# A change to a kernel

A Trainium2 kernel in Tile for eight cores. Each change is traced through the code before it is run; then its result is given, and at the end why.

## The inputs

From the reference program:

~~~python
kernel_name = 'mk_adaln_ffn_d1_seqx_r4_c4f3bc'
~~~

The reference program's inputs, by name, type and shape, before any split over the cores:

~~~text
x: bfloat16 [8, 256, 512]
cond_2048: bfloat16 [8, 512]
L0_cond_W_ih: bfloat16 [512, 1536]
L0_cond_W_hh: bfloat16 [512, 1536]
L0_cond_b_ih: bfloat16 [1536]
L0_cond_b_hh: bfloat16 [1536]
L0_ffn_w_gate: bfloat16 [512, 8]
L0_ffn_w_gate_up: bfloat16 [8, 512, 512]
L0_ffn_w_down: bfloat16 [8, 256, 512]
L0_ffn_w_sh_gate_up: bfloat16 [512, 2048]
L0_ffn_w_sh_down: bfloat16 [1024, 512]
~~~

## The kernel

This version passes the check below.

~~~python
from concourse import mybir
from concourse.masks import make_identity
from concourse.replica_groups import get_cc_xor_peer_info
A = mybir.AluOpType
F = mybir.ActivationFunctionType
BF = mybir.dt.bfloat16
F16 = mybir.dt.float16
F32 = mybir.dt.float32
SWEEPS = 7
GROUP = [list(range(8))]
def input_shard_spec():
    batch = ("core_a", "core_b", "hbm")
    return {"x": (batch, None, None), "cond_2048": (batch, None)}
def kernel(tc, ins, outs):
    nc = tc.nc
    out = outs[0]
    with tc.sbuf_pool(name="sb", bufs=1) as sb, tc.sbuf_pool(name="wk", bufs=2) as wk, tc.psum_pool(name="ps", bufs=1) as ps:
        def T(shape, dt, name):
            return sb.tile(shape, dt, name=name)
        def P(i, shape, name, dt=F32):
            return ps.tile(shape, dt, name=name, tag=f"b{i}")
        xn = T([128, 2, 512], BF, "xn")
        nc.sync.dma_start(out=xn[:], in_=ins["x"][0].rearrange("(i p) d -> p i d", p=128))
        bias2 = T([2, 1536], BF, "bias2")
        cn = T([4, 128], BF, "cn")
        nc.scalar.dma_start(out=cn[:], in_=ins["cond_2048"][0].rearrange("(k p) -> k p", p=128))
        nc.scalar.dma_start(out=bias2[0:1, :], in_=ins["L0_cond_b_hh"][None, :])
        nc.scalar.dma_start(out=bias2[1:2, :], in_=ins["L0_cond_b_ih"][None, :])
        wih = [[T([128, 2, 3, 256], BF, f"wih{q}{h}") for h in range(2)] for q in range(2)]
        wih_src = ins["L0_cond_W_ih"].rearrange("(h k p) (g q c) -> q h p k g c", h=2, p=128, g=3, q=2)
        for q in range(2):
            for h in range(2):
                for k in range(2):
                    nc.sync.dma_start(out=wih[q][h][:, k], in_=wih_src[q, h, :, k])
        whh = [T([128, 1536], BF, f"whh{k}") for k in range(4)]
        for k in range(4):
            nc.sync.dma_start(out=whh[k][:], in_=ins["L0_cond_W_hh"][k * 128:(k + 1) * 128, :])
        wg = T([128, 4, 8], BF, "wg")
        nc.sync.dma_start(out=wg[:], in_=ins["L0_ffn_w_gate"].rearrange("(k p) e -> p k e", p=128))
        wsg = T([128, 4, 2048], BF, "wsg")
        nc.sync.dma_start(out=wsg[:], in_=ins["L0_ffn_w_sh_gate_up"].rearrange("(k p) f -> p k f", p=128))
        wgu = [T([128, 4, 512], BF, f"wgu{e}") for e in range(8)]
        for e in range(8):
            nc.sync.dma_start(out=wgu[e][:], in_=ins["L0_ffn_w_gate_up"][e].rearrange("(k p) f -> p k f", p=128))
        wsd = T([128, 8, 512], BF, "wsd")
        nc.sync.dma_start(out=wsd[:], in_=ins["L0_ffn_w_sh_down"].rearrange("(i p) d -> p i d", p=128))
        wd = T([128, 16, 512], BF, "wd")
        nc.sync.dma_start(out=wd[:], in_=ins["L0_ffn_w_down"].rearrange("e (i p) d -> p (e i) d", p=128))
        ident = T([128, 128], BF, "ident")
        make_identity(nc, ident[:])
        ones2 = T([2, 256], BF, "ones2")
        nc.vector.memset(ones2[:], 1.0)
        sel_i = T([2, 256], BF, "sel_i")
        nc.vector.memset(sel_i[:], 1.0)
        nc.vector.memset(sel_i[0:1, :], 0.0)
        dl = [[T([128, 260], BF, f"dl{j}_{v}") for v in range(3)] for j in range(4)]
        for j in range(4):
            for v in range(2):
                nc.gpsimd.memset(dl[j][v][:, 1:2], 0.0)
        hf = [[T([128, 256], F16, f"hf{j}_{v}") for v in range(2)] for j in range(4)]
        hS = [T([128, 260], F16, f"hS{j}") for j in range(4)]
        hT = [t[:, 2:258] for t in hS]
        iota8 = T([128, 8], F32, "iota8")
        nc.gpsimd.iota(iota8[:], pattern=[[1, 8]], base=0, channel_multiplier=0, allow_small_or_imprecise_dtypes=True)
        warm = T([128, 512], BF, "warm")
        nc.vector.memset(warm[:], 1.0)
        wp = P(0, [128, 512], "wp")
        for i in range(8):
            nc.tensor.matmul(wp[:], lhsT=warm[:, 0:128], rhs=warm[:], start=True, stop=True, skip_group_check=True)
        tr = [P(6 + i, [128, 4, 128], f"tr{i}", BF) for i in range(2)]
        xT = T([128, 4, 256], BF, "xT")
        for i in range(2):
            for k in range(4):
                nc.tensor.transpose(tr[i][:, k, :], xn[:, i, k * 128:(k + 1) * 128], ident[:])
            nc.vector.tensor_copy(out=xT[:, :, i * 128:(i + 1) * 128], in_=tr[i][:])
        trc = P(5, [128, 4], "trc", BF)
        nc.tensor.transpose(trc[:], cn[:], ident[0:4, 0:4])
        h0 = T([128, 4], F32, "h0")
        nc.vector.tensor_copy(out=h0[:], in_=trc[:])
        for j in range(4):
            nc.vector.tensor_copy(out=dl[j][2][:, 1:2], in_=h0[:, j:j + 1])
            nc.vector.tensor_copy(out=hS[j][:, 1:2], in_=h0[:, j:j + 1])
        ga = [P(2 * j, [128, 2, 256], f"ga{j}") for j in range(4)]
        gb = [P(2 * j + 1, [128, 2, 256], f"gb{j}") for j in range(4)]
        def mm(o, w, r, start=False):
            nc.tensor.matmul(o, lhsT=w, rhs=r, start=start, stop=True, skip_group_check=True)
        def col(g, j):
            return slice(g * 512 + j * 128, g * 512 + (j + 1) * 128)
        def x_gates(pa, pb, j):
            q, c = j // 2, (j % 2) * 128
            for k in range(4):
                w = wih[q][k // 2]
                mm(pa[:, 0, :], w[:, k % 2, 0, c:c + 128], xT[:, k, :], start=(k == 0))
                mm(pb[:, 1, :], w[:, k % 2, 2, c:c + 128], xT[:, k, :], start=(k == 0))
                mm(pb[:, 0, :], w[:, k % 2, 1, c:c + 128], xT[:, k, :])
            mm(pa[:, 0, :], bias2[:, col(0, j)], ones2[:])
            mm(pa[:, 1, :], bias2[0:1, col(2, j)], ones2[0:1, :])
            mm(pb[:, 1, :], bias2[:, col(2, j)], sel_i[:])
            mm(pb[:, 0, :], bias2[:, col(1, j)], ones2[:])
        def h_gates(pa, pb, j, k, hk):
            mm(pa[:, 0, :], whh[k][:, col(0, j)], hk)
            mm(pa[:, 1, :], whh[k][:, col(2, j)], hk)
            mm(pb[:, 0, :], whh[k][:, col(1, j)], hk)
        for j in range(4):
            x_gates(ga[j], gb[j], j)
        i_n = [T([128, 256], F16, f"i_n{j}") for j in range(4)]
        def cell(pa, pb, xin, j, h):
            r = wk.tile([128, 256], F16, name="r")
            nc.scalar.activation(out=r[:], in_=pa[:, 0, :], func=F.Sigmoid)
            t1 = wk.tile([128, 256], F16, name="t1")
            nc.vector.tensor_tensor(out=t1[:], in0=r[:], in1=pa[:, 1, :], op=A.mult)
            t2 = wk.tile([128, 256], F16, name="t2")
            nc.vector.tensor_tensor(out=t2[:], in0=t1[:], in1=xin, op=A.add)
            z = wk.tile([128, 256], F16, name="z")
            nc.scalar.activation(out=z[:], in_=pb[:, 0, :], func=F.Sigmoid)
            zc = wk.tile([128, 256], F16, name="zc")
            nc.scalar.activation(out=zc[:], in_=pb[:, 0, :], func=F.Sigmoid, scale=-1.0)
            n = wk.tile([128, 256], F16, name="n")
            nc.scalar.activation(out=n[:], in_=t2[:], func=F.Tanh)
            b = wk.tile([128, 256], F16, name="b")
            nc.vector.tensor_tensor(out=b[:], in0=zc[:], in1=n[:], op=A.mult)
            nc.vector.tensor_tensor_scan(out=h, data0=z[:], data1=b[:], initial=h0[:, j:j + 1], op0=A.mult, op1=A.add)
        def slot(m, j, deltas):
            for k, d in deltas:
                h_gates(ga[j], gb[j], j, k, d[:, 1:257])
            if m == 0:
                nc.scalar.activation(out=i_n[j][:], in_=gb[j][:, 1, :], func=F.Copy)
            h = hT[j] if m == SWEEPS else hf[j][m % 2][:]
            cell(ga[j], gb[j], i_n[j][:], j, h)
            d = dl[j][2] if m == 0 else dl[j][m % 2]
            if m == 0:
                nc.gpsimd.tensor_copy(out=d[:, 2:258], in_=h)
            else:
                nc.gpsimd.tensor_tensor(out=d[:, 2:258], in0=h, in1=hf[j][(m - 1) % 2][:], op=A.subtract)
            return d
        hist = []
        applied = [[-1] * 4 for _ in range(4)]
        for m in range(SWEEPS + 1):
            for j in range(4):
                s = 4 * m + j
                ds = []
                if m > 0:
                    lag = 3 if m < SWEEPS else max(1, j + 1)
                    for s2 in range(max(0, s - 8), s - lag + 1):
                        if s2 > applied[j][s2 % 4]:
                            ds.append((s2 % 4, hist[s2]))
                            applied[j][s2 % 4] = s2
                hist.append(slot(m, j, ds))
        acts = T([128, 24, 256], BF, "acts")
        def gu_w(i, k, half):
            if i < 8:
                return wsg[:, k, half * 1024 + i * 128: half * 1024 + (i + 1) * 128]
            e, ii = divmod(i - 8, 2)
            return wgu[e][:, k, half * 256 + ii * 128: half * 256 + (ii + 1) * 128]
        def pair_mm(p, i, ks):
            for k in ks:
                for half in range(2):
                    mm(p[:, half, :], gu_w(i, k, half), hT[k], start=(k == 0 and half == 0))
        def pair_act(p, i, cb):
            sg = wk.tile([128, 256], BF, name="sg", bufs=4)
            nc.scalar.activation(out=sg[:], in_=p[:, 0, :], func=F.Silu)
            if cb is not None:
                sc = wk.tile([128, 256], BF, name="sc", bufs=4)
                nc.gpsimd.tensor_tensor(out=sc[:], in0=sg[:], in1=cb, op=A.mult)
                sg = sc
            nc.vector.tensor_tensor(out=acts[:, i, :], in0=sg[:], in1=p[:, 1, :], op=A.mult)
        lgs = T([128, 2, 8], F32, "lgs")
        comb = T([128, 2, 8], BF, "comb")
        m8 = T([128, 2, 8], F32, "m8")
        ix = T([128, 2, 8], mybir.dt.uint32, "ix")
        ixf = T([128, 2, 2], F32, "ixf")
        wt = T([128, 2, 2], F32, "wt")
        df = T([128, 2], F32, "df")
        th = T([128, 2], F32, "th")
        e1 = T([128, 2, 8], F32, "e1")
        e2 = T([128, 2, 8], F32, "e2")
        cbs = T([128, 8, 256], BF, "cbs")
        def router():
            lg = P(6, [128, 2, 8], "lg")
            for i in range(2):
                for k in range(4):
                    mm(lg[:, i, :], hT[k][:, i * 128:(i + 1) * 128], wg[:, k, :], start=(i == 0 and k == 0))
            nc.vector.tensor_copy(out=lgs[:], in_=lg[:])
            for i in range(2):
                nc.vector.max(out=m8[:, i, :], in_=lgs[:, i, :])
            for i in range(2):
                nc.vector.max_index(out=ix[:, i, :], in_max=m8[:, i, :], in_values=lgs[:, i, :])
            nc.vector.tensor_tensor(out=df[:], in0=m8[:, :, 0], in1=m8[:, :, 1], op=A.subtract)
            nc.scalar.activation(out=th[:], in_=df[:], func=F.Tanh, scale=0.5)
            nc.vector.tensor_copy(out=ixf[:], in_=ix[:, :, 0:2])
            nc.vector.tensor_scalar(wt[:, :, 0], th[:], 0.5, 0.5, A.mult, A.add)
            nc.vector.tensor_scalar(wt[:, :, 1], th[:], -0.5, 0.5, A.mult, A.add)
            for i in range(2):
                nc.vector.tensor_scalar(e1[:, i, :], iota8[:], ixf[:, i, 0:1], wt[:, i, 0:1], A.is_equal, A.mult)
                nc.vector.tensor_scalar(e2[:, i, :], iota8[:], ixf[:, i, 1:2], wt[:, i, 1:2], A.is_equal, A.mult)
            nc.vector.tensor_tensor(out=comb[:], in0=e1[:], in1=e2[:], op=A.add)
        def ffn_up(extra=None):
            pr = [P(i, [128, 2, 256], f"pp{i}") for i in range(6)]
            for i in range(6):
                pair_mm(pr[i], i, (0, 1, 2))
            router()
            for i in range(6):
                pair_mm(pr[i], i, (3,))
                pair_act(pr[i], i, None)
            for i in range(6, 8):
                p = P(i % 6, [128, 2, 256], "pp")
                pair_mm(p, i, range(4))
                pair_act(p, i, None)
            for q in range(4):
                cp = P(6 + q % 2, [128, 2, 256], "cp")
                for ee in range(2):
                    for i in range(2):
                        mm(cp[:, ee, i * 128:(i + 1) * 128], comb[:, i, 2 * q + ee:2 * q + ee + 1].broadcast_to([128, 128]), ident[:], start=(ee == 0 and i == 0))
                nc.scalar.activation(out=cbs[:, 2 * q:2 * q + 2, :], in_=cp[:], func=F.Copy)
            for i in range(8, 24):
                p = P(i % 6, [128, 2, 256], "pp")
                pair_mm(p, i, range(4))
                pair_act(p, i, cbs[:, (i - 8) // 2, :])
                if i == 11 and extra is not None:
                    extra()
        ones1 = T([128, 1], BF, "ones1")
        nc.vector.memset(ones1[:], 1.0)
        nrm = T([128, 2, 2], F32, "nrm")
        okb = T([128, 2], BF, "okb")
        def squares(deltas):
            return [sq_t(src) for j in range(4) for src in (deltas[j], hT[j])]
        def sq_t(src):
            sq = wk.tile([128, 256], BF, name="sq", bufs=8)
            nc.gpsimd.tensor_tensor(out=sq[:], in0=src, in1=src, op=A.mult)
            return sq
        def unconverged(sqs, flag):
            p = P(7, [128, 2, 2], "nrmp")
            for n, sq in enumerate(sqs):
                for i in range(2):
                    mm(p[:, i, n % 2:n % 2 + 1], sq[:, i * 128:(i + 1) * 128], ones1[:], start=(n == 0 and i == 0))
            nc.vector.tensor_copy(out=nrm[:], in_=p[:])
            nc.vector.scalar_tensor_tensor(out=okb[:], in0=nrm[:, :, 0], scalar=65536.0, in1=nrm[:, :, 1], op0=A.mult, op1=A.is_le)
            cnt = P(7, [1, 1], "cnt")
            for i in range(2):
                mm(cnt[:], okb[:, i:i + 1], ones1[:], start=(i == 0))
            nc.vector.tensor_scalar(flag[:], cnt[:], -1.0, 256.0, A.mult, A.add)
        def sweep(last_h=None):
            for j in range(4):
                pa = P(2 * (j % 2), [128, 2, 256], "fa")
                pb = P(2 * (j % 2) + 1, [128, 2, 256], "fb")
                x_gates(pa, pb, j)
                for k in range(4):
                    h_gates(pa, pb, j, k, hS[k][:, 1:257])
                xin = wk.tile([128, 256], F16, name="xin")
                nc.scalar.activation(out=xin[:], in_=pb[:, 1, :], func=F.Copy)
                h = hT[j]
                if last_h is not None:
                    h = hf[j][0][:]
                cell(pa, pb, xin[:], j, h)
                if last_h is not None:
                    nc.vector.tensor_tensor(out=dl[j][0][:, 2:258], in0=h, in1=hT[j], op=A.subtract)
                    nc.vector.tensor_copy(out=hT[j], in_=h)
        pieces = [(0, 0, 512), (1, 0, 256), (1, 256, 512)]
        def down(n):
            i, a, b = pieces[n]
            o = P(6 + n % 2, [128, b - a], "od")
            for c in range(24):
                mm(o[:], acts[:, c, i * 128:(i + 1) * 128], wsd[:, c, a:b] if c < 8 else wd[:, c - 8, a:b], start=(c == 0))
            nc.vector.tensor_tensor(out=mine[n][:], in0=o[:], in1=xn[:, i, a:b], op=A.add)
        mine = [T([128, b - a], BF, f"mine{n}") for n, (i, a, b) in enumerate(pieces)]
        every = [T([128, 8, b - a], BF, f"every{n}") for n, (i, a, b) in enumerate(pieces)]
        flag = T([1, 1], mybir.dt.int32, "flag")
        flag2 = T([1, 1], mybir.dt.int32, "flag2")
        sqs = squares([hist[4 * SWEEPS + j][:, 2:258] for j in range(4)])
        ffn_up(lambda: unconverged(sqs, flag))
        down(0)
        bad = nc.values_load(flag[0:1, 0:1], min_val=0, max_val=256)
        with tc.If(bad > 0):
            with tc.For_i(0, 5, 1):
                sweep()
            sweep(last_h=True)
            unconverged(squares([dl[j][0][:, 2:258] for j in range(4)]), flag2)
            bad2 = nc.values_load(flag2[0:1, 0:1], min_val=0, max_val=256)
            with tc.If(bad2 > 0):
                with tc.For_i(0, 256, 1):
                    sweep()
            ffn_up()
            down(0)
        arrive = sum(bin(get_cc_xor_peer_info(r, r).peer_dma_mask).count("1") for r in range(1, 8))
        with tc.collective(replica_groups=GROUP, shared_outs=[e[:] for e in every], sems=len(pieces)) as cc:
            for n, (i, a, b) in enumerate(pieces):
                if n:
                    down(n)
                for arm in tc.SwitchCoreId([mybir.EngineType.Pool, mybir.EngineType.SP]):
                    rank = arm.logical % 8
                    if rank:
                        to = get_cc_xor_peer_info(arm.logical, rank, node_id_4=arm.node_id_4)
                        cc.remote_dma(every[n][:, rank, :], mine[n][:], remote_sem=cc.sems[n], pid=to.peer_pid,
                                      routing_id=to.peer_routing_id, dma_engine_mask=to.peer_dma_mask)
                    else:
                        if n == 0:
                            cc.wait_entry_barrier(synchronizes=[e[:] for e in every])
                        rows = slice(i * 128, (i + 1) * 128)
                        nc.sync.dma_start(out=out[0, rows, a:b], in_=mine[n][:])
                        cc.wait_inc(cc.sems[n], arrive, acquire=[every[n][:]])
                        nc.sync.dma_start(out=out[1:8, rows, a:b].rearrange("r p d -> p r d"), in_=every[n][:, 1:8, :])
~~~

## The check

Each version is built for the chip and then run in the instruction-level simulator with its race detector on. The run must end, and the outputs must be finite and agree with the reference within bounds. A version can fail by a data race, a semaphore race, a deadlock, NaN or inf, wrong values, a read of memory that it has not written, or a refusal by the build. The simulator fills memory that was never written with NaN and refuses most reads of bytes that still belong to an earlier tile. Tile gives a tile its slot at its first write; tiles of one tag take their slots in the order in which the code first writes them, while other ready work may be reordered; a deadlock over slots is found when the kernel is built.

## Change 1, to the kernel above

~~~diff
--- before.py
+++ after.py
@@ -6,7 +6,7 @@
 BF = mybir.dt.bfloat16
 F16 = mybir.dt.float16
 F32 = mybir.dt.float32
-SWEEPS = 7
+SWEEPS = 6
 GROUP = [list(range(8))]
 def input_shard_spec():
     batch = ("core_a", "core_b", "hbm")
@@ -48,15 +48,15 @@
         nc.sync.dma_start(out=wd[:], in_=ins["L0_ffn_w_down"].rearrange("e (i p) d -> p (e i) d", p=128))
         ident = T([128, 128], BF, "ident")
         make_identity(nc, ident[:])
-        ones2 = T([2, 256], BF, "ones2")
+        ones2 = T([2, 128], BF, "ones2")
         nc.vector.memset(ones2[:], 1.0)
-        sel_i = T([2, 256], BF, "sel_i")
+        sel_i = T([2, 128], BF, "sel_i")
         nc.vector.memset(sel_i[:], 1.0)
         nc.vector.memset(sel_i[0:1, :], 0.0)
-        dl = [[T([128, 260], BF, f"dl{j}_{v}") for v in range(3)] for j in range(4)]
+        dl = [[[T([128, 132], BF, f"dl{j}_{v}_{w}") for w in range(3)] for v in range(2)] for j in range(4)]
         for j in range(4):
-            for v in range(2):
-                nc.gpsimd.memset(dl[j][v][:, 1:2], 0.0)
+            nc.gpsimd.memset(dl[j][0][0][:, 1:2], 0.0)
+            nc.gpsimd.memset(dl[j][0][1][:, 1:2], 0.0)
         hf = [[T([128, 256], F16, f"hf{j}_{v}") for v in range(2)] for j in range(4)]
         hS = [T([128, 260], F16, f"hS{j}") for j in range(4)]
         hT = [t[:, 2:258] for t in hS]
@@ -78,74 +78,78 @@
         h0 = T([128, 4], F32, "h0")
         nc.vector.tensor_copy(out=h0[:], in_=trc[:])
         for j in range(4):
-            nc.vector.tensor_copy(out=dl[j][2][:, 1:2], in_=h0[:, j:j + 1])
+            nc.vector.tensor_copy(out=dl[j][0][2][:, 1:2], in_=h0[:, j:j + 1])
             nc.vector.tensor_copy(out=hS[j][:, 1:2], in_=h0[:, j:j + 1])
-        ga = [P(2 * j, [128, 2, 256], f"ga{j}") for j in range(4)]
-        gb = [P(2 * j + 1, [128, 2, 256], f"gb{j}") for j in range(4)]
         def mm(o, w, r, start=False):
             nc.tensor.matmul(o, lhsT=w, rhs=r, start=start, stop=True, skip_group_check=True)
         def col(g, j):
             return slice(g * 512 + j * 128, g * 512 + (j + 1) * 128)
-        def x_gates(pa, pb, j):
+        def x_gates(p, j, v):
             q, c = j // 2, (j % 2) * 128
+            xs = slice(v * 128, (v + 1) * 128)
             for k in range(4):
                 w = wih[q][k // 2]
-                mm(pa[:, 0, :], w[:, k % 2, 0, c:c + 128], xT[:, k, :], start=(k == 0))
-                mm(pb[:, 1, :], w[:, k % 2, 2, c:c + 128], xT[:, k, :], start=(k == 0))
-                mm(pb[:, 0, :], w[:, k % 2, 1, c:c + 128], xT[:, k, :])
-            mm(pa[:, 0, :], bias2[:, col(0, j)], ones2[:])
-            mm(pa[:, 1, :], bias2[0:1, col(2, j)], ones2[0:1, :])
-            mm(pb[:, 1, :], bias2[:, col(2, j)], sel_i[:])
-            mm(pb[:, 0, :], bias2[:, col(1, j)], ones2[:])
-        def h_gates(pa, pb, j, k, hk):
-            mm(pa[:, 0, :], whh[k][:, col(0, j)], hk)
-            mm(pa[:, 1, :], whh[k][:, col(2, j)], hk)
-            mm(pb[:, 0, :], whh[k][:, col(1, j)], hk)
+                for g, o in ((0, 0), (1, 1), (2, 3)):
+                    mm(p[:, o, :], w[:, k % 2, g, c:c + 128], xT[:, k, xs], start=(k == 0 and g == 0))
+            mm(p[:, 0, :], bias2[:, col(0, j)], ones2[:])
+            mm(p[:, 1, :], bias2[:, col(1, j)], ones2[:])
+            mm(p[:, 2, :], bias2[0:1, col(2, j)], ones2[0:1, :])
+            mm(p[:, 3, :], bias2[:, col(2, j)], sel_i[:])
+        def h_gates(p, j, k, hk):
+            mm(p[:, 2, :], whh[k][:, col(2, j)], hk)
+            mm(p[:, 0, :], whh[k][:, col(0, j)], hk)
+            mm(p[:, 1, :], whh[k][:, col(1, j)], hk)
+        ga = [[P(2 * j + v, [128, 4, 128], f"ga{j}{v}") for v in range(2)] for j in range(4)]
         for j in range(4):
-            x_gates(ga[j], gb[j], j)
-        i_n = [T([128, 256], F16, f"i_n{j}") for j in range(4)]
-        def cell(pa, pb, xin, j, h):
-            r = wk.tile([128, 256], F16, name="r")
-            nc.scalar.activation(out=r[:], in_=pa[:, 0, :], func=F.Sigmoid)
-            t1 = wk.tile([128, 256], F16, name="t1")
-            nc.vector.tensor_tensor(out=t1[:], in0=r[:], in1=pa[:, 1, :], op=A.mult)
-            t2 = wk.tile([128, 256], F16, name="t2")
-            nc.vector.tensor_tensor(out=t2[:], in0=t1[:], in1=xin, op=A.add)
-            z = wk.tile([128, 256], F16, name="z")
-            nc.scalar.activation(out=z[:], in_=pb[:, 0, :], func=F.Sigmoid)
-            zc = wk.tile([128, 256], F16, name="zc")
-            nc.scalar.activation(out=zc[:], in_=pb[:, 0, :], func=F.Sigmoid, scale=-1.0)
-            n = wk.tile([128, 256], F16, name="n")
+            for v in range(2):
+                x_gates(ga[j][v], j, v)
+        i_n = [[T([128, 128], F16, f"i_n{j}{v}") for v in range(2)] for j in range(4)]
+        def cell(p, xin, h, before, add):
+            rz = wk.tile([128, 2, 128], F16, name="rz", bufs=4)
+            nc.scalar.activation(out=rz[:], in_=p[:, 0:2, :], func=F.Sigmoid)
+            t1 = wk.tile([128, 128], F16, name="t1", bufs=4)
+            nc.vector.tensor_tensor(out=t1[:], in0=rz[:, 0, :], in1=p[:, 2, :], op=A.mult)
+            t2 = wk.tile([128, 128], F16, name="t2", bufs=4)
+            add.tensor_tensor(out=t2[:], in0=t1[:], in1=xin, op=A.add)
+            zc = wk.tile([128, 128], F16, name="zc", bufs=4)
+            nc.scalar.activation(out=zc[:], in_=p[:, 1, :], func=F.Sigmoid, scale=-1.0)
+            n = wk.tile([128, 128], F16, name="n", bufs=4)
             nc.scalar.activation(out=n[:], in_=t2[:], func=F.Tanh)
-            b = wk.tile([128, 256], F16, name="b")
+            b = wk.tile([128, 128], F16, name="b", bufs=4)
             nc.vector.tensor_tensor(out=b[:], in0=zc[:], in1=n[:], op=A.mult)
-            nc.vector.tensor_tensor_scan(out=h, data0=z[:], data1=b[:], initial=h0[:, j:j + 1], op0=A.mult, op1=A.add)
-        def slot(m, j, deltas):
+            nc.vector.tensor_tensor_scan(out=h, data0=rz[:, 1, :], data1=b[:], initial=before, op0=A.mult, op1=A.add)
+        def state(m, j):
+            return hT[j] if m == SWEEPS else hf[j][m % 2][:]
+        def slot(m, j, v, deltas):
+            p = ga[j][v]
             for k, d in deltas:
-                h_gates(ga[j], gb[j], j, k, d[:, 1:257])
+                h_gates(p, j, k, d[:, 1:129])
             if m == 0:
-                nc.scalar.activation(out=i_n[j][:], in_=gb[j][:, 1, :], func=F.Copy)
-            h = hT[j] if m == SWEEPS else hf[j][m % 2][:]
-            cell(ga[j], gb[j], i_n[j][:], j, h)
-            d = dl[j][2] if m == 0 else dl[j][m % 2]
+                nc.scalar.activation(out=i_n[j][v][:], in_=p[:, 3, :], func=F.Copy)
+            h = state(m, j)
+            cell(p, i_n[j][v][:], h[:, v * 128:(v + 1) * 128], h[:, 127:128] if v else h0[:, j:j + 1], ADD[v])
+            d = dl[j][v][2 if m == 0 else m % 2]
+            new = h[:, v * 127:(v + 1) * 128]
             if m == 0:
-                nc.gpsimd.tensor_copy(out=d[:, 2:258], in_=h)
+                nc.gpsimd.tensor_copy(out=d[:, 2 - v:130], in_=new)
             else:
-                nc.gpsimd.tensor_tensor(out=d[:, 2:258], in0=h, in1=hf[j][(m - 1) % 2][:], op=A.subtract)
+                nc.gpsimd.tensor_tensor(out=d[:, 2 - v:130], in0=new, in1=hf[j][(m - 1) % 2][:, v * 127:(v + 1) * 128], op=A.subtract)
             return d
-        hist = []
+        ADD = (nc.vector, nc.gpsimd)
+        hist = [[], []]
         applied = [[-1] * 4 for _ in range(4)]
         for m in range(SWEEPS + 1):
             for j in range(4):
                 s = 4 * m + j
-                ds = []
+                todo = []
                 if m > 0:
-                    lag = 3 if m < SWEEPS else max(1, j + 1)
+                    lag = 1 if m == SWEEPS and j == 0 else 2
                     for s2 in range(max(0, s - 8), s - lag + 1):
                         if s2 > applied[j][s2 % 4]:
-                            ds.append((s2 % 4, hist[s2]))
+                            todo.append(s2)
                             applied[j][s2 % 4] = s2
-                hist.append(slot(m, j, ds))
+                for v in range(2):
+                    hist[v].append(slot(m, j, v, [(s2 % 4, hist[v][s2]) for s2 in todo]))
         acts = T([128, 24, 256], BF, "acts")
         def gu_w(i, k, half):
             if i < 8:
@@ -223,11 +227,15 @@
         nrm = T([128, 2, 2], F32, "nrm")
         okb = T([128, 2], BF, "okb")
         def squares(deltas):
-            return [sq_t(src) for j in range(4) for src in (deltas[j], hT[j])]
-        def sq_t(src):
-            sq = wk.tile([128, 256], BF, name="sq", bufs=8)
-            nc.gpsimd.tensor_tensor(out=sq[:], in0=src, in1=src, op=A.mult)
-            return sq
+            sqs = []
+            for j in range(4):
+                sq = wk.tile([128, 256], BF, name="sq", bufs=8)
+                for v in range(2):
+                    nc.gpsimd.tensor_tensor(out=sq[:, v * 128:(v + 1) * 128], in0=deltas[j][v], in1=deltas[j][v], op=A.mult)
+                sh = wk.tile([128, 256], BF, name="sh", bufs=8)
+                nc.gpsimd.tensor_tensor(out=sh[:], in0=hT[j], in1=hT[j], op=A.mult)
+                sqs += [sq, sh]
+            return sqs
         def unconverged(sqs, flag):
             p = P(7, [128, 2, 2], "nrmp")
             for n, sq in enumerate(sqs):
@@ -239,53 +247,56 @@
             for i in range(2):
                 mm(cnt[:], okb[:, i:i + 1], ones1[:], start=(i == 0))
             nc.vector.tensor_scalar(flag[:], cnt[:], -1.0, 256.0, A.mult, A.add)
-        def sweep(last_h=None):
+        def sweep(last=False):
             for j in range(4):
-                pa = P(2 * (j % 2), [128, 2, 256], "fa")
-                pb = P(2 * (j % 2) + 1, [128, 2, 256], "fb")
-                x_gates(pa, pb, j)
-                for k in range(4):
-                    h_gates(pa, pb, j, k, hS[k][:, 1:257])
-                xin = wk.tile([128, 256], F16, name="xin")
-                nc.scalar.activation(out=xin[:], in_=pb[:, 1, :], func=F.Copy)
-                h = hT[j]
-                if last_h is not None:
-                    h = hf[j][0][:]
-                cell(pa, pb, xin[:], j, h)
-                if last_h is not None:
-                    nc.vector.tensor_tensor(out=dl[j][0][:, 2:258], in0=h, in1=hT[j], op=A.subtract)
+                for v in range(2):
+                    p = P(v, [128, 4, 128], "fa")
+                    x_gates(p, j, v)
+                    for k in range(4):
+                        h_gates(p, j, k, hS[k][:, 1 + v * 128:129 + v * 128])
+                    xin = wk.tile([128, 128], F16, name="xin")
+                    nc.scalar.activation(out=xin[:], in_=p[:, 3, :], func=F.Copy)
+                    h = hf[j][0][:] if last else hT[j]
+                    half = slice(v * 128, (v + 1) * 128)
+                    cell(p, xin[:], h[:, half], h[:, 127:128] if v else h0[:, j:j + 1], nc.vector)
+                    if last:
+                        nc.vector.tensor_tensor(out=fd[:, j, half], in0=h[:, half], in1=hT[j][:, half], op=A.subtract)
+                if last:
                     nc.vector.tensor_copy(out=hT[j], in_=h)
+        fd = T([128, 4, 256], BF, "fd")
         pieces = [(0, 0, 512), (1, 0, 256), (1, 256, 512)]
-        def down(n):
+        def down(n, o=None):
             i, a, b = pieces[n]
-            o = P(6 + n % 2, [128, b - a], "od")
+            if o is None:
+                o = P(6 + n % 2, [128, b - a], "od")
             for c in range(24):
                 mm(o[:], acts[:, c, i * 128:(i + 1) * 128], wsd[:, c, a:b] if c < 8 else wd[:, c - 8, a:b], start=(c == 0))
-            nc.vector.tensor_tensor(out=mine[n][:], in0=o[:], in1=xn[:, i, a:b], op=A.add)
+            return o
         mine = [T([128, b - a], BF, f"mine{n}") for n, (i, a, b) in enumerate(pieces)]
         every = [T([128, 8, b - a], BF, f"every{n}") for n, (i, a, b) in enumerate(pieces)]
         flag = T([1, 1], mybir.dt.int32, "flag")
         flag2 = T([1, 1], mybir.dt.int32, "flag2")
-        sqs = squares([hist[4 * SWEEPS + j][:, 2:258] for j in range(4)])
+        sqs = squares([[hist[v][4 * SWEEPS + j][:, 2:130] for v in range(2)] for j in range(4)])
         ffn_up(lambda: unconverged(sqs, flag))
-        down(0)
+        o = down(0)
         bad = nc.values_load(flag[0:1, 0:1], min_val=0, max_val=256)
         with tc.If(bad > 0):
             with tc.For_i(0, 5, 1):
                 sweep()
-            sweep(last_h=True)
-            unconverged(squares([dl[j][0][:, 2:258] for j in range(4)]), flag2)
+            sweep(last=True)
+            unconverged(squares([[fd[:, j, v * 128:(v + 1) * 128] for v in range(2)] for j in range(4)]), flag2)
             bad2 = nc.values_load(flag2[0:1, 0:1], min_val=0, max_val=256)
             with tc.If(bad2 > 0):
                 with tc.For_i(0, 256, 1):
                     sweep()
             ffn_up()
-            down(0)
+            down(0, o)
         arrive = sum(bin(get_cc_xor_peer_info(r, r).peer_dma_mask).count("1") for r in range(1, 8))
         with tc.collective(replica_groups=GROUP, shared_outs=[e[:] for e in every], sems=len(pieces)) as cc:
             for n, (i, a, b) in enumerate(pieces):
                 if n:
-                    down(n)
+                    o = down(n)
+                nc.vector.tensor_tensor(out=mine[n][:], in0=o[:], in1=xn[:, i, a:b], op=A.add)
                 for arm in tc.SwitchCoreId([mybir.EngineType.Pool, mybir.EngineType.SP]):
                     rank = arm.logical % 8
                     if rank:
~~~

### Trace

1. The diff, in order.
- `SWEEPS` 7→6, so slots run s = 0..27.
- `ones2` and `sel_i` shrink to 128 columns. `dl` becomes [j][v][w], each tile [128,132], with the memsets and the `h0` write moved to v=0.
- `x_gates` and `h_gates` use one bank `p` of [128,4,128]. `ga[j][v]` takes tag b(2j+v). `i_n` is split by half.
- `cell` uses `rz` and 128-wide temporaries with bufs=4, an initial value `before`, and an engine `add`.
- `slot`, `state`, `ADD`, `hist[v]` and the lags change.
- `squares` uses tags `sq` and `sh`.
- `sweep` loops over halves on b0 and b1. `fd` is new.
- `down(n, o=None)` returns its PSUM tile. The add into `mine[n]` moves into the collective loop. The repair branch calls `down(0, o)`.

2. PSUM accumulation. A [128,4,128] fp32 tile is 2048 bytes, one bank. Do four regions in one bank lose their sums? At k=0, g=0, `start` clears the bank's bits and writes region 0. Regions 1 and 3 follow with `start=False` and overwrite. Region 2 is first written by its bias matmul on clear bits. No later start comes, so the sums stand. The Trainium skill's PSUM page states this idiom for disjoint columns.

3. Gate mapping. `((0,0),(1,1),(2,3))` sends r to 0, z to 1 and the input n to 3, and `h_gates` sends the hidden n to 2. `cell` reads sigmoid over 0:2, multiplies `rz[:,0]` by p[:,2], and scans with `rz[:,1]`. The indices agree. ACT reading p[:,1] and DVE reading p[:,2] share a bank, but both belong to one Tile tensor, for which Tile serializes two engines.

4. Delta halves. For v=0, `new` is h[0:128], 128 wide, into d[2:130], and column 1 holds h0 or 0. For v=1, `new` is h[127:256], 129 wide, into d[1:130]. The matmul reads d[1:129]: h[-1..126] and h[127..254]. Every byte read has a writer: w=2 column 1 from `h0`, w=0 and 1 column 1 from the memsets, v=1 column 1 from the delta instruction itself.

5. Schedule by hand. s=4: s2 = 0,1,2. s=5: 0..3. s=6: 0..4, where 0 and 4 both apply for k=0. s=8: 3,4,5,6. s=24, lag 1: 19..23. s=27: 22..25. Is a delta overwritten before use? A version is rewritten at s2+8; gate j picks s2 up by about s2+5. At s=24, `dl[0][v][0]` is rewritten by m=6, while m=4's s2=16 was taken by s=21 at the latest. No delta is lost. m=6 subtracts `hf[j][1]`, which m=5 wrote.

6. Operand legality. The GpSimd add takes t1, xin and t2, all SBUF. For v=1 the scan's `before` is fp16 [P,1]; the Trainium skill's VectorE page allows a pointer scalar at its own dtype. h[:,127] is written by the v=0 scan before the v=1 scan reads it, and Tile orders the two. `ADD` and `fd` are bound before their functions are called. `squares` yields sq, sh alternately, so `n % 2` still separates delta from state. Tags `sq` and `sh` get 4 tiles each of 8.

7. Space. `sh` adds 4096 bytes, `fd` 2048, `dl` 384; `xin` drops 512 and the cell tags stay at 7168. The large tiles (weights 98304, `every` 16384, `acts` 12288, wk 19968 and the rest) come to roughly 176 KiB against about 208 usable. This closes.

8. The life of `o`. `o = down(0)` creates `P(6, [128, 512], "od")`, tag b6, in a pool with `bufs=1`, so tag b6 has a single slot. Before the change, its last reader was the add inside `down`, so b6 was free before the If. Now the accessors of this same tile are:
- the 24 matmuls before the If;
- the 24 matmuls of `down(0, o)` inside the If;
- the add `in0=o[:]` at n=0 of the collective loop.

9. Is another b6 tile first written between those accessors? In the If, `ffn_up()` runs before `down(0, o)`. It calls `router()`, with `lg = P(6, [128, 2, 8], "lg")`, and then `cp = P(6 + q % 2, ...)`, which is b6 at q=0 and q=2. The first write of `lg` needs the one b6 slot, and the old `o` holds it until all its accessors are done.

10. Can scheduling move the accessors ahead of `lg`? `down(0, o)` reads `acts[:, c, 0:128]` for c=0..23. For c ≥ 8, `acts` comes from `pair_act(p, i, cbs[...])`; `cbs` comes from `cp`, `cp` from `comb`, and `comb` from `lgs`, a copy of `lg`. So `lg` needs `o` released; the release needs `down(0, o)`; `down(0, o)` needs `acts` 8..23; and those need `lg`. The cycle does not open under reordering. The final add outside the If also cannot run before that If, which is scheduled as a unit.

11. Does a never-taken branch save it? The If is a runtime test on `bad`, but its body is traced and allocated at build time. The slot wait exists whether or not `bad` is zero.

12. Other tiles near it. In the branch, `sweep` uses b0 and b1 and `unconverged` uses b7; the earlier tiles there are finished. In the collective loop, n=1 takes b7 and n=2 takes b6 after the n=0 add, which is traced before it. Only the branch clashes.

13. Weighing. The half splitting, indices, deltas and space trace clean. The one fault is `o` held on the single b6 slot across an `ffn_up` that needs b6 and feeds `down(0, o)`. It holds on every schedule and is met while the kernel is being built, ahead of any value or race question. The forecast is a slot deadlock.

Verdict before the run: it deadlocks (chance of passing: 4 in 100).

### Result

The version deadlocked.

~~~text
concourse.bass_interp.DeadlockException: Deadlock detected!
Tile lg_3444 (needed by I-3445, InstMatmult from kernel.py::84) is waiting for a slot of tag 'b6' of pool 'ps' (bufs=1); all of that tag's slots are held by od_2212.
Tile sg_3611 (needed by I-3612, InstActivation from kernel.py::165) is waiting for a slot of tag 'sg' (without tag= or offset=, a tile's tag is its name) of pool 'wk' (bufs=4); all of that tag's slots are held by sg_3555, sg_3569, sg_3583, sg_3597.
Tile pp_3630 (needed by I-3631, InstMatmult from kernel.py::84) is waiting for a slot of tag 'b2' of pool 'ps' (bufs=1); all of that tag's slots are held by pp_3546.
Tile pp_3644 (needed by I-3645, InstMatmult from kernel.py::84) is waiting for a slot of tag 'b3' of pool 'ps' (bufs=1); all of that tag's slots are held by pp_3560.
Tile pp_3658 (needed by I-3659, InstMatmult from kernel.py::84) is waiting for a slot of tag 'b4' of pool 'ps' (bufs=1); all of that tag's slots are held by pp_3574.
Tile pp_3672 (needed by I-3673, InstMatmult from kernel.py::84) is waiting for a slot of tag 'b5' of pool 'ps' (bufs=1); all of that tag's slots are held by pp_3588.
Tile pp_3686 (needed by I-3687, InstMatmult from kernel.py::84) is waiting for a slot of tag 'b0' of pool 'ps' (bufs=1); all of that tag's slots are held by pp_3602.
Tile pp_3700 (needed by I-3701, InstMatmult from kernel.py::84) is waiting for a slot of tag 'b1' of pool 'ps' (bufs=1); all of that tag's slots are held by pp_3616.
If the tiles on a line above must be live at the same time, raise bufs= for their tag or give some of them another tag.
Core 0, ins I-3446, InstMatmult from kernel.py::84 deadlocked waiting for instruction I-3445, InstMatmult from kernel.py::84 to start in instruction I-3446
Core 0, ins I-3447, InstMatmult from kernel.py::84 deadlocked waiting for instruction I-3446, InstMatmult from kernel.py::84 to start in instruction I-3447
[cut]
~~~

## Trying a fix

Steps 8 to 10 found this fault. The message's od_2212 is the `o` of `down(0)` before the If, and lg_3444 is `router()`'s tile in the branch's `ffn_up()`. All eight banks serve `ffn_up`, so another tag cures nothing; each sum must leave PSUM inside `down`.

~~~diff
--- before.py
+++ after.py
@@ -266,11 +266,10 @@
         fd = T([128, 4, 256], BF, "fd")
         pieces = [(0, 0, 512), (1, 0, 256), (1, 256, 512)]
-        def down(n, o=None):
+        def down(n):
             i, a, b = pieces[n]
-            if o is None:
-                o = P(6 + n % 2, [128, b - a], "od")
+            o = P(6 + n % 2, [128, b - a], "od")
             for c in range(24):
                 mm(o[:], acts[:, c, i * 128:(i + 1) * 128], wsd[:, c, a:b] if c < 8 else wd[:, c - 8, a:b], start=(c == 0))
-            return o
+            nc.vector.tensor_tensor(out=mine[n][:], in0=o[:], in1=xn[:, i, a:b], op=A.add)
         mine = [T([128, b - a], BF, f"mine{n}") for n, (i, a, b) in enumerate(pieces)]
         every = [T([128, 8, b - a], BF, f"every{n}") for n, (i, a, b) in enumerate(pieces)]
@@ -279,5 +278,5 @@
         sqs = squares([[hist[v][4 * SWEEPS + j][:, 2:130] for v in range(2)] for j in range(4)])
         ffn_up(lambda: unconverged(sqs, flag))
-        o = down(0)
+        down(0)
         bad = nc.values_load(flag[0:1, 0:1], min_val=0, max_val=256)
         with tc.If(bad > 0):
@@ -291,11 +290,10 @@
                     sweep()
             ffn_up()
-            down(0, o)
+            down(0)
         arrive = sum(bin(get_cc_xor_peer_info(r, r).peer_dma_mask).count("1") for r in range(1, 8))
         with tc.collective(replica_groups=GROUP, shared_outs=[e[:] for e in every], sems=len(pieces)) as cc:
             for n, (i, a, b) in enumerate(pieces):
                 if n:
-                    o = down(n)
-                nc.vector.tensor_tensor(out=mine[n][:], in0=o[:], in1=xn[:, i, a:b], op=A.add)
+                    down(n)
                 for arm in tc.SwitchCoreId([mybir.EngineType.Pool, mybir.EngineType.SP]):
                     rank = arm.logical % 8
~~~

Each `od` tile now ends with its own add, so b6 is free before the branch's `lg`, and the branch's `down(0)` takes a fresh tile and rewrites `mine[0]` before its send. No space is added. The remaining risk is what the deadlock hid: six delta sweeps with shorter lags, the half-wise scans and the `fd` repair path. The indices and delta lifetimes recount cleanly, so a pass is likely. Chance of passing: 88 in 100.

The patched version passed the check.

The run confirms that ending each `od` tile inside `down` removes the wait; it was not run on a chip. The patch cures the fault for the check but gives up the deferred add and the one `o` shared by both `down(0)` calls. "another tag cures nothing" holds only for moving `o`, and "each sum must leave PSUM inside `down`" is false: `o` could keep b6 if `lg` and the branch's `cp` took b7. That place is not proven by this run.

## Why change 1 failed

The rule is that a tile keeps its slot until its last access, and a tag with `bufs=1` has one slot. A tile first written between two accesses of the holder cannot share that tag if a later access of the holder depends on it. The check states that a slot is given at the first write; the message shows the holding.

Before the change each `down(0)` made its own tile and ended with its own add, so nothing held b6 across the If.

On a chip. The build stops while the instructions are being ordered, so no program exists and nothing reaches a chip.

The trace in hindsight. Steps 8 to 10 decided it: the accessors of `o`, the b6 tiles between them, and the dependency that leads back to `down(0, o)`. The message confirms the pair. Step 11, that an untaken branch does not help, is borne out by a stop that came while the instructions were being ordered.

The failing build stopped before any values or races could be tested. The patched version keeps the half splitting, the one-bank gates and the GpSimd add, and passed the check with them, which settles those doubts for the check only. The result does not show whether `bad` was above zero, so it does not show that the `fd` repair path was run.

To carry over. When a change makes a tile live longer, list every tile of the same tag first written between its first and last access, and check whether a later access depends on one of them that must wait for this tile's slot.
